# A change to a kernel

A Trainium2 kernel in raw Bass. Each change is traced through the code before it is run; then its result is given, and at the end why.

## The inputs

From the reference program:

~~~python
kernel_name = 'mk_gnn_preln_d1_gnn_r64_5bf248'
_drawn_inputs = setup_inputs
def setup_inputs(seed: int=0):
    np.random.seed(seed)
    _w = jnp.asarray
    def _rec_inputs():
        import jax
        import jax.numpy as jnp
        _gk = jax.random.key(seed)
        x = -0.0002117 + 1 * jax.random.normal(jax.random.fold_in(_gk, 1), (50000, 256), jnp.float32)
        src = jax.random.randint(jax.random.fold_in(_gk, 2), (25000,), 0, 50000, jnp.int32)
        dst = jnp.minimum((50000 * jax.random.uniform(jax.random.fold_in(_gk, 3), (25000,)) ** 2.0).astype(jnp.int32), 49999)
        _o = jnp.argsort(dst, stable=True)
        src = src[_o]
        dst = dst[_o]
        edge_weight = jax.random.uniform(jax.random.fold_in(_gk, 12), (25000,), jnp.float32, 0.0, 0.999998)
        edge_weight_n2 = jax.random.uniform(jax.random.fold_in(_gk, 13), (25000,), jnp.float32, 0.0, 0.999998)
        return (x, src, dst, edge_weight, edge_weight_n2)
    x, src, dst, edge_weight, edge_weight_n2 = _rec_inputs()
    def _L0_gnn_setup():
        import jax, jax.numpy as jnp
        import numpy as np
        N_NODES = 100000
        N_EDGES = 12500
        DIM = 256
        EPS = 1e-05
        key = jax.random.key(seed)
        ks = jax.random.split(key, 12)
        H = DIM
        s = 1.0 / np.sqrt(H)
        s2 = 1.0 / np.sqrt(2 * H)
        return {'feat': jax.random.normal(ks[0], (N_NODES, DIM), dtype=jnp.float32), 'src': jax.random.randint(ks[1], (N_EDGES,), 0, N_NODES, dtype=jnp.int32), 'dst': jax.random.randint(ks[2], (N_EDGES,), 0, N_NODES, dtype=jnp.int32), 'iw': jax.random.uniform(ks[3], (N_EDGES,), dtype=jnp.float32), 'ow': jax.random.uniform(ks[4], (N_EDGES,), dtype=jnp.float32), 'gamma': jnp.ones((DIM,), jnp.float32), 'beta': jnp.zeros((DIM,), jnp.float32), 'W_in': jax.random.uniform(ks[5], (H, H), jnp.float32, -s, s), 'b_in': jax.random.uniform(ks[6], (H,), jnp.float32, -s, s), 'W_out': jax.random.uniform(ks[7], (H, H), jnp.float32, -s, s), 'b_out': jax.random.uniform(ks[8], (H,), jnp.float32, -s, s), 'W_x2i': jax.random.uniform(ks[9], (2 * H, 2 * H), jnp.float32, -s2, s2), 'b_x2i': jax.random.uniform(ks[10], (2 * H,), jnp.float32, -s2, s2), 'W_h2h': jax.random.uniform(ks[11], (H, 2 * H), jnp.float32, -s, s)}
    _L0_gnn_all = _L0_gnn_setup()
    _L0_gnn_in = {k: v for k, v in _L0_gnn_all.items() if k in ('gamma', 'beta', 'W_in', 'b_in', 'W_out', 'b_out', 'W_x2i', 'b_x2i', 'W_h2h')}
    del _L0_gnn_all
    return {'x': x, 'src': src, 'dst': dst, 'edge_weight': edge_weight, 'edge_weight_n2': edge_weight_n2, 'L0_gnn_gamma': _L0_gnn_in['gamma'], 'L0_gnn_beta': _L0_gnn_in['beta'], 'L0_gnn_W_in': _L0_gnn_in['W_in'], 'L0_gnn_b_in': _L0_gnn_in['b_in'], 'L0_gnn_W_out': _L0_gnn_in['W_out'], 'L0_gnn_b_out': _L0_gnn_in['b_out'], 'L0_gnn_W_x2i': _L0_gnn_in['W_x2i'], 'L0_gnn_b_x2i': _L0_gnn_in['b_x2i'], 'L0_gnn_W_h2h': _L0_gnn_in['W_h2h']}
def setup_inputs(seed=0):
    import zlib
    import numpy as np
    out = dict(_drawn_inputs(seed))
    spreads = {'L0_gnn_gamma': (1.0, 0.2), 'L0_gnn_beta': (0.0, 0.1)}
    factors = {'edge_weight': 3.547,
     'edge_weight_n2': 3.508,
     'L0_gnn_b_in': 8.0,
     'L0_gnn_b_out': 8.0,
     'L0_gnn_b_x2i': 6.216}
    for name, (base, spread) in spreads.items():
        noise = np.random.default_rng([zlib.crc32(name.encode()), seed]).standard_normal(out[name].shape)
        drawn = base * np.exp(spread * noise) if base else spread * noise
        out[name] = jnp.asarray(drawn.astype(out[name].dtype))
    for name, factor in factors.items():
        out[name] = (out[name] * factor).astype(out[name].dtype)
    return out
~~~

## The kernel

This version passes the check below. Parts that the changes do not touch are left out, as marked.

~~~python
from contextlib import ExitStack
import concourse.bass as bass
from concourse import mybir
import numpy as np
F32 = mybir.dt.float32
F32R = mybir.dt.float32r
I32 = mybir.dt.int32
U32 = mybir.dt.uint32
ALU = mybir.AluOpType
ACT = mybir.ActivationFunctionType
P = 128
EPS = 1e-5
SLOTS = 4
IN, OUT = 0, 1
def value(engine, n):
    return n if isinstance(n, int) else engine.to_reg(n)
def before(engine, sem, step, lag, per=1):
    if not (isinstance(step, int) and step < lag):
        engine.wait_ge(sem, (step - lag + 1) * per)
def build(nc, x, src, dst, w_in_edge, w_out_edge, gamma, beta, W_in, b_in, W_out, b_out, W_x2i, b_x2i, W_h2h, out):
    N, D = x.shape
    E = src.shape[0]
    H2 = W_h2h.shape[1]
    KC = D // P
    ROWS = 4
    GROUP = P * ROWS
    FULL = N // GROUP
    REST = N - FULL * GROUP
    REST_ROWS = -(-REST // P)
    REST_P = REST // REST_ROWS
    GROUPS = FULL + 1
    BODIES = FULL // SLOTS
    assert 0 < REST and REST % (16 * REST_ROWS) == 0 and FULL - BODIES * SLOTS == 1 and KC == 2 and H2 == 2 * D
    TILES = -(-E // P)
    LAST_E = E - (TILES - 1) * P
    assert TILES % SLOTS == 0 and P < TILES <= 2 * P and 0 < LAST_E < P
    DUMMY = N
    PAD_ROW = N + 2 * P
    PRE_PER_P = -(-(PAD_ROW + 1) // P)
    PRE_ROWS = PRE_PER_P * P
    CLEARS = 2 * BODIES
    CLEAR = PRE_PER_P // CLEARS
    CLEARS_AHEAD = 4
    REST_CLEARS = [(r, min(CLEAR, PRE_PER_P - r)) for r in range(CLEARS * CLEAR, PRE_PER_P, CLEAR)]
    assert CLEARS % CLEARS_AHEAD == 0 and len(REST_CLEARS) <= CLEARS_AHEAD
    pre = nc.dram_tensor("pre_gates", [PRE_ROWS, H2], F32).ap()
    pre_by_p = pre.rearrange("(p r) f -> p (r f)", p=P)
    x_full = x[0:FULL * GROUP, :].rearrange("(g p r) f -> p g (r f)", p=P, r=ROWS)
    x_rest = x[FULL * GROUP:N, :].rearrange("(p r) f -> p (r f)", r=REST_ROWS)
    out_full = out[0:FULL * GROUP, :].rearrange("(g p r) f -> p g (r f)", p=P, r=ROWS)
    out_rest = out[FULL * GROUP:N, :].rearrange("(p r) f -> p (r f)", r=REST_ROWS)
    pre_full = pre[0:FULL * GROUP, :].rearrange("(g p r) f -> p g (r f)", p=P, r=ROWS)
    pre_rest = pre[FULL * GROUP:N, :].rearrange("(p r) f -> p (r f)", r=REST_ROWS)
    ctx = ExitStack()
    with ctx:
        def sb(name, shape, dt=F32):
            return ctx.enter_context(nc.sbuf_tensor(name, shape, dt))
        def sem(name):
            return ctx.enter_context(nc.semaphore(name))
# ... lines 60 to 76 left out
        M = sb("M", [P, 2, KC, H2])
# ... lines 78 to 93 left out
        xs = sb("xs", [P, SLOTS, ROWS, D])
        hs = sb("hs", [P, SLOTS, ROWS, D])
# ... lines 96 to 100 left out
        ln_mv = sb("ln_mv", [P, SLOTS, ROWS, 2])
        ln_std = sb("ln_std", [P, SLOTS, ROWS])
        ln_r = sb("ln_r", [P, GROUPS, ROWS])
        ln_b = sb("ln_b", [P, GROUPS, ROWS])
        col_stats = sb("col_stats", [P, KC, GROUPS, 6])
# ... lines 106 to 128 left out
        s4 = sb("s4", [4, SLOTS, 2, P], F32R)
        pres = sb("pres", [P, SLOTS, ROWS, H2])
        pres_flat = pres[:, :, :, :].rearrange("p b r f -> p (b r f)")
        zeros = pres_flat[:, 0:CLEAR * H2]
        NEW = pres_flat.shape[1] - 2 * SLOTS * H2
        assert CLEAR * H2 <= NEW
        pre_new = [[pres_flat[:, NEW + (d * SLOTS + b) * H2:NEW + (d * SLOTS + b + 1) * H2] for b in range(SLOTS)] for d in range(2)]
        hT_hi, hT_lo = gT_hi, gT_lo
        bank = [ctx.enter_context(nc.psum_tensor(f"bank{i}", [P, 512], F32)) for i in range(8)]
        hT_ps1 = [[bank[2 * s + c] for c in range(KC)] for s in range(2)]
        idx_ps = [bank[s][:, 0:2 * P].rearrange("p (d r) -> p d r", d=2) for s in range(2)]
        s_ps = [bank[s][0:4, 2 * P:4 * P] for s in range(2)]
        gT_ps = [bank[2 + s][:, :].rearrange("p (d c r) -> p d c r", d=2, c=KC) for s in range(2)]
        pre_ps = [[bank[4 + 2 * d + s] for s in range(2)] for d in range(2)]
        hT_ps3 = [bank[s][:, :].rearrange("p (j c r) -> p j c r", j=2, c=KC) for s in range(4)]
        node_ps = [bank[4 + j] for j in range(4)]
        def sems(names):
            return [sem(name) for name in names.split()]
        pool_const, pool_self, pads_set, edges_in, weights_in = sems("pool_const pool_self pads_set edges_in weights_in")
# ... lines 148 to 152 left out
        stats_ready, var_ready, std_ready, rstd_ready, ln_ready = sems("stats_ready var_ready std_ready rstd_ready ln_ready")
        h_ready, hT_ready, hT_used = sems("h_ready hT_ready hT_used")
# ... lines 155 to 165 left out
        node_in = [sem(f"node_in_{b}") for b in range(SLOTS)]
        out_stored = [sem(f"out_stored_{b}") for b in range(SLOTS)]
        h3_ready, h3T_ready, h3T_hi, h3T_lo, own_ready, gates_in, gates_ready = sems(
            "h3_ready h3T_ready h3T_hi h3T_lo own_ready gates_in gates_ready")
        bn_scaled, bn_h_ready, diff_ready, gated_ready, mixed, summed = sems(
            "bn_scaled bn_h_ready diff_ready gated_ready mixed summed")
        block = ctx.enter_context(nc.Block())
        def size(group):
            return (REST_P, REST_ROWS) if isinstance(group, int) and group == GROUPS - 1 else (P, ROWS)
        def over_groups(engine, step):
            for b in range(SLOTS):
                step(b, 0, b)
            with engine.Fori(1, BODIES) as i:
                for b in range(SLOTS):
                    step(i * SLOTS + b, i, b)
            for group in range(BODIES * SLOTS, GROUPS):
                step(group, BODIES, group % SLOTS)
        def over_tiles(engine, step):
            for t in range(2 * SLOTS):
                step(t, t // SLOTS, t % SLOTS)
            with engine.Fori(2, TILES // SLOTS - 1) as i:
                for b in range(SLOTS):
                    step(i * SLOTS + b, i, b)
            for t in range(TILES - SLOTS, TILES):
                step(t, t // SLOTS, t % SLOTS)
        def over_pairs(engine, step):
            for group in range(SLOTS):
                for q in range(2):
                    step(Pair(group, 0, group, q))
            with engine.Fori(1, BODIES - 1) as i:
                for b in range(SLOTS):
                    for q in range(2):
                        step(Pair(i * SLOTS + b, i, b, q))
            for group in range((BODIES - 1) * SLOTS, GROUPS):
                for q in range(2):
                    step(Pair(group, group // SLOTS, group % SLOTS, q))
        class Pair:
            def __init__(self, group, turn, slot, q):
                self.group, self.turn, self.slot, self.q = group, turn, slot, q
                self.parts, rows = size(group)
                self.j0, self.j1 = 2 * q, min(2 * q + 2, rows)
                self.rows = self.j1 - self.j0
                self.index = group * 2 + q
                self.buf = (2 * slot + q) % 4
                self.there = not isinstance(group, int) or 0 <= group < GROUPS
            def shifted(self, k):
                groups, q = divmod(self.q + k, 2)
                turns, slot = divmod(self.slot + groups, SLOTS)
                return Pair(self.group + groups, self.turn + turns, slot, q)
        LAST = Pair(GROUPS - 1, (GROUPS - 1) // SLOTS, (GROUPS - 1) % SLOTS, 1)
        def is_first(step):
            return isinstance(step, int) and step == 0
        def flat(ap):
            return ap.rearrange("p r f -> p (r f)")
        @block.sync
        def _(sp):
            sp.wait_ge(pads_set, 2)
            tail = TILES - 1 - P
            for a, rows in ((dst, edge_rows_i[:, 0]), (src, edge_rows_i[:, 1]),
                            (w_in_edge, edge_rows[:, 2]), (w_out_edge, edge_rows[:, 3])):
                sp.dma_start(rows[:, 0, :], a[0:P * P].rearrange("(t e) -> t e", e=P)).then_inc(edges_in, 16)
                sp.dma_start(rows[0:tail, 1, :],
                             a[P * P:(TILES - 1) * P].rearrange("(t e) -> t e", e=P)).then_inc(edges_in, 16)
                sp.dma_start(rows[tail:tail + 1, 1, 0:LAST_E],
                             a[(TILES - 1) * P:E].rearrange("(t e) -> t e", t=1)).then_inc(edges_in, 16)
            def load1(group, turn, b):
                before(sp, h_ready, group, SLOTS)
                n_p, n_r = size(group)
                if n_p == P:
                    sp.dma_start(flat(xs[:, b]), x_full[:, bass.ds(group, 1), :].rearrange("p a f -> p (a f)")).then_inc(x_in[b], 16)
                else:
                    sp.dma_start(flat(xs[0:n_p, b, 0:n_r]), x_rest).then_inc(x_in[b], 16)
            over_groups(sp, load1)
            sp.wait_ge(h_ready, GROUPS)
            sp.wait_ge(scattered, 32 * TILES)
            def load3(group, turn, b):
                before(sp, out_stored[b], turn, 1, 16)
                n_p, n_r = size(group)
                if n_p == P:
                    sp.dma_start(flat(xs[:, b]), x_full[:, bass.ds(group, 1), :].rearrange("p a f -> p (a f)")).then_inc(node_in[b], 16)
                    sp.dma_start(flat(pres[:, b]), pre_full[:, bass.ds(group, 1), :].rearrange("p a f -> p (a f)")).then_inc(node_in[b], 16)
                else:
                    sp.dma_start(flat(xs[0:n_p, b, 0:n_r]), x_rest).then_inc(node_in[b], 16)
                    sp.dma_start(flat(pres[0:n_p, b, 0:n_r]), pre_rest).then_inc(node_in[b], 16)
            def store3(group, b):
                sp.wait_ge(summed, group * 2 + 2)
                n_p, n_r = size(group)
                if n_p == P:
                    sp.dma_start(out_full[:, bass.ds(group, 1), :].rearrange("p a f -> p (a f)"), flat(xs[:, b])).then_inc(out_stored[b], 16)
                else:
                    sp.dma_start(out_rest, flat(xs[0:n_p, b, 0:n_r])).then_inc(out_stored[b], 16)
            AHEAD = SLOTS - 1
            for group in range(AHEAD):
                load3(group, 0, group)
            for group in range(SLOTS):
                load3(group + AHEAD, (group + AHEAD) // SLOTS, (group + AHEAD) % SLOTS)
                store3(group, group)
            with sp.Fori(1, BODIES - 1) as i:
                for b in range(SLOTS):
                    load3(i * SLOTS + (b + AHEAD), i + (b + AHEAD) // SLOTS, (b + AHEAD) % SLOTS)
                    store3(i * SLOTS + b, b)
            for group in range((BODIES - 1) * SLOTS, GROUPS):
                if group + AHEAD < GROUPS:
                    load3(group + AHEAD, (group + AHEAD) // SLOTS, (group + AHEAD) % SLOTS)
                store3(group, group % SLOTS)
            for b in range(SLOTS):
                sp.wait_ge(out_stored[b], 16 * len(range(b, GROUPS, SLOTS)))
        @block.gpsimd
        def _(pool):
            nc.gpsimd.memset(ident[:], 0.0)
            nc.gpsimd.memset(earlier[:], 1.0)
            nc.gpsimd.iota(iota_i[:], pattern=[[P, 2]], base=0, channel_multiplier=1).then_inc(pool_self, 1)
            pool.wait_ge(pool_self, 1)
            nc.gpsimd.affine_select(out=ident[:], in_=ident[:], compare_op=ALU.not_equal, fill=1.0, base=0,
                                    pattern=[[-1, P]], channel_multiplier=1)
            nc.gpsimd.affine_select(out=earlier[:], in_=earlier[:], compare_op=ALU.is_gt, fill=0.0, base=0,
                                    pattern=[[-1, P]], channel_multiplier=1)
            nc.gpsimd.memset(ones[:], 1.0).then_inc(pool_const, 1)
            nc.gpsimd.memset(zeros, 0.0).then_inc(zeros_set, 1)
            pool.dma_start(Wmsg[:, IN], W_in.rearrange("(c p) n -> p c n", p=P)).then_inc(weights_in, 16)
            pool.dma_start(Wmsg[:, OUT], W_out.rearrange("(c p) n -> p c n", p=P)).then_inc(weights_in, 16)
# ... lines 287 to 303 left out
            def gather(t, b):
                before(pool, g_ready, t, SLOTS)
                nc.gpsimd.tensor_copy(gidx[:, b, :], gather_cols[:, bass.ds(t, 1), :].rearrange("p a d -> p (a d)")).then_inc(gidx_ready, 1)
                copied = value(pool, t + 1)
                pool.wait_ge(edge_tables, 1)
                pool.wait_ge(gidx_ready, copied)
                for d in range(2):
                    nc.gpsimd.indirect_dma_start(
                        out=xg[d][b][:, :], out_offset=None, in_=x,
                        in_offset=bass.IndirectOffsetOnAxis(ap=gidx[:, b, d:d + 1], axis=0)).then_inc(gathered[b], 16)
            def scatter(t, b):
                pool.wait_ge(rows_u_ready, t + 1)
                pool.wait_ge(pre_in_saved, t + 1)
                pool.wait_ge(pre_out_saved, t + 1)
                if is_first(t):
                    for k in range(CLEARS_AHEAD):
                        pool.wait_ge(pre_cleared[k], 16 * (CLEARS // CLEARS_AHEAD + (k < len(REST_CLEARS))))
                else:
                    added = value(pool, t * 32)
                    pool.wait_ge(edge_tables, 1)
                    pool.wait_ge(scattered, added)
                for d in range(2):
                    nc.gpsimd.indirect_dma_start(
                        out=pre, out_offset=bass.IndirectOffsetOnAxis(ap=rows_u[d][b][:, 0:1], axis=0),
                        in_=pre_new[d][b][:, :], in_offset=None, compute_op=ALU.add).then_inc(scattered, 16)
            pool.wait_ge(edge_tables, 1)
            for t in range(SLOTS):
                gather(t, t)
            def tile(t, turn, b):
                scatter(t, b)
                if not (isinstance(t, int) and t + SLOTS >= TILES):
                    gather(t + SLOTS, b)
            over_tiles(pool, tile)
            def normalize(p):
                pool.wait_ge(h3T_ready, p.index + 1)
                h = hs[0:p.parts, p.slot, p.j0:p.j1, :]
                nc.gpsimd.tensor_tensor(h, h, A_rows[0:p.parts, 0:p.rows, :], ALU.mult).then_inc(bn_scaled, 1)
                pool.wait_ge(bn_scaled, p.index + 1)
                nc.gpsimd.tensor_tensor(h, h, C_rows[0:p.parts, 0:p.rows, :], ALU.add).then_inc(bn_h_ready, 1)
            def finish(p):
                pool.wait_ge(mixed, p.index + 1)
                xr = xs[0:p.parts, p.slot, p.j0:p.j1, :]
                nc.gpsimd.tensor_tensor(xr, xr, hs[0:p.parts, p.slot, p.j0:p.j1, :], ALU.add).then_inc(summed, 1)
            def pair(p):
                if p.shifted(1).there:
                    normalize(p.shifted(1))
                if p.shifted(-3).there:
                    finish(p.shifted(-3))
            normalize(Pair(0, 0, 0, 0))
            over_pairs(pool, pair)
            for k in (-2, -1, 0):
                finish(LAST.shifted(k))
        @block.scalar
        def _(act):
            act.wait_ge(pads_set, 1)
            act.wait_ge(M_ready, 2 * KC)
            def relu_rows(group, b, j0, j1):
                n_p, _ = size(group)
                for j in range(j0, j1):
                    ins = nc.scalar.activation(hs[0:n_p, b, j, :], xs[0:n_p, b, j, :], ACT.Relu,
                                               bias=ln_b[0:n_p, bass.ds(group, 1), j], scale=ln_r[0:n_p, bass.ds(group, 1), j])
                return ins
            def nodes1(group, turn, b):
                n_p, n_r = size(group)
                act.wait_ge(var_ready, group + 1)
                nc.scalar.activation(ln_std[0:n_p, b, 0:n_r], ln_mv[0:n_p, b, 0:n_r, 1], ACT.Sqrt,
                                     bias=eps_col[0:n_p, :]).then_inc(std_ready, 1)
                act.wait_ge(ln_ready, group + 1)
                before(act, hT_ready, group, SLOTS)
                relu_rows(group, b, 0, n_r).then_inc(h_ready, 1)
            over_groups(act, nodes1)
            act.wait_ge(bn_var, 1)
            nc.scalar.activation(bn_std[:], bn_mv[:, :, 1], ACT.Sqrt, bias=eps_col[:]).then_inc(bn_std_ready, 1)
            def save_in(t, b):
                act.wait_ge(pre_in_ready, t + 1)
                before(act, scattered, t, SLOTS, 32)
                before(act, pre_out_ready, t, SLOTS)
                nc.scalar.copy(pre_new[IN][b][:, :], pre_ps[IN][b % 2][:, :]).then_inc(pre_in_saved, 1)
            def save_out(t, b):
                act.wait_ge(pre_out_ready, t + 1)
                before(act, scattered, t, SLOTS, 32)
                nc.scalar.copy(pre_new[OUT][b][:, :], pre_ps[OUT][b % 2][:, :]).then_inc(pre_out_saved, 1)
            def tile(t, turn, b):
                act.wait_ge(evar_ready, t + 1)
                nc.scalar.activation(e_std[:, b, :], e_mv[:, b, :, 1], ACT.Sqrt, bias=eps_col[:]).then_inc(estd_ready, 1)
                act.wait_ge(eln_ready, t + 1)
                before(act, gT_ready, t, SLOTS)
                for d in range(2):
# ... lines 392 to 394 left out
                if not (isinstance(t, int) and t < 2):
                    save_out(t - 2, (b - 2) % SLOTS)
                act.wait_ge(gT_ready, t + 1)
                before(act, projected, t, SLOTS)
                nc.scalar.copy(gT_hi[:, b], gT_ps[b % 2])
                nc.scalar.copy(s_hi[:, b].rearrange("p d r -> p (d r)"), s_ps[b % 2]).then_inc(gT_hi_ready, 1)
                if not is_first(t):
                    save_in(t - 1, (b - 1) % SLOTS)
            over_tiles(act, tile)
            save_out(TILES - 2, (TILES - 2) % SLOTS)
            save_in(TILES - 1, (TILES - 1) % SLOTS)
            save_out(TILES - 1, (TILES - 1) % SLOTS)
            def relu3(p):
                act.wait_ge(node_in[p.slot], p.turn * 32 + 32)
                before(act, summed, p.index, 2 * SLOTS)
                relu_rows(p.group, p.slot, p.j0, p.j1).then_inc(h3_ready, 1)
            def save_hi(p):
                act.wait_ge(h3T_ready, p.index + 1)
                before(act, own_ready, p.index, 4)
                nc.scalar.copy(hT_hi[:, p.buf, 0:p.rows, :, 0:p.parts], hT_ps3[p.buf][:, 0:p.rows, :, 0:p.parts]).then_inc(h3T_hi, 1)
            def tanh(p):
                act.wait_ge(gates_in, p.index + 1)
                gates = pres[0:p.parts, p.slot, p.j0:p.j1, :]
                nc.scalar.activation(gates, gates, ACT.Tanh).then_inc(gates_ready, 1)
            def pair(p):
                if p.shifted(4).there:
                    relu3(p.shifted(4))
                if p.shifted(1).there:
                    save_hi(p.shifted(1))
                if p.shifted(-1).there:
                    tanh(p.shifted(-1))
            for k in range(4):
                relu3(Pair(0, 0, 0, 0).shifted(k))
            save_hi(Pair(0, 0, 0, 0))
            over_pairs(act, pair)
            tanh(LAST)
        @block.vector
        def _(dve):
            v = nc.vector
            own = [0]
            def link(ins):
                own[0] += 1
                ins.then_inc(dve_self, 1)
                dve.wait_ge(dve_self, own[0])
            v.memset(eps_col[:], EPS).then_inc(pads_set, 1)
            v.memset(edge_rows_i[:], PAD_ROW)
# ... lines 441 to 458 left out
            for d in range(2):
                dve.wait_ge(WT_ready, d + 1)
                v.tensor_copy(WmsgT[:, d], bank[2 + d][:, :].rearrange("p (c n) -> p c n", c=KC)).then_inc(WT_saved, 1)
            for d in range(2):
                for c in range(KC):
                    dve.wait_ge(M_ready, d * KC + c + 1)
                    v.tensor_copy(M[:, d, c, :], bank[4 + d * KC + c][:, :]).then_inc(M_saved, 1)
            def columns(group, b):
                n_p, n_r = size(group)
                dve.wait_ge(hT_ready, group + 1)
                for c in range(KC):
                    ins = v.bn_stats(col_stats[:, c, bass.ds(group, 1), :].rearrange("p a s -> p (a s)"), hT_ps1[b % 2][c][:, 0:n_r * n_p])
                ins.then_inc(hT_used, 1)
            def nodes1(group, turn, b):
                n_p, n_r = size(group)
                dve.wait_ge(x_in[b], turn * 16 + 16)
                for j in range(n_r):
                    ins = v.bn_stats(ln_stats[0:n_p, b, j, :], xs[0:n_p, b, j, :])
                ins.then_inc(stats_ready, 1)
                done = value(dve, group + 1)
                dve.wait_ge(pool_const, 1)
                dve.wait_ge(stats_ready, done)
                for j in range(n_r):
                    ins = v.bn_aggr(ln_mv[0:n_p, b, j, :], ln_stats[0:n_p, b, j, :])
                ins.then_inc(var_ready, 1)
                if not is_first(group):
                    columns(group - 1, b - 1)
                dve.wait_ge(std_ready, group + 1)
                r = ln_r[0:n_p, bass.ds(group, 1), 0:n_r].rearrange("p a j -> p (a j)")
                v.reciprocal(r, ln_std[0:n_p, b, 0:n_r]).then_inc(rstd_ready, 1)
                dve.wait_ge(rstd_ready, group + 1)
                v.scalar_tensor_tensor(ln_b[0:n_p, bass.ds(group, 1), 0:n_r].rearrange("p a j -> p (a j)"),
                                       ln_mv[0:n_p, b, 0:n_r, 0], -1.0, r, ALU.mult, ALU.mult).then_inc(ln_ready, 1)
            over_groups(dve, nodes1)
            columns(GROUPS - 1, (GROUPS - 1) % SLOTS)
            dve.wait_ge(hT_used, GROUPS)
            for c in range(KC):
                ins = v.bn_aggr(bn_mv[:, c, :], col_stats[:, c].rearrange("p g s -> p (g s)"))
            ins.then_inc(bn_var, 1)
            dve.wait_ge(weights_in, 14 * 16)
            dve.wait_ge(bn_std_ready, 1)
            link(v.reciprocal(bn_rstd[:], bn_std[:]))
            link(v.tensor_tensor(bn_A[:], gb[:, 0], bn_rstd[:], ALU.mult))
            link(v.tensor_tensor(bn_t[:], bn_mv[:, :, 0], bn_A[:], ALU.mult))
# ... lines 503 to 509 left out
            def halved(to, frm, scale):
                v.tensor_scalar(to[:, 0:D], frm[:, 0:D], scale, 0.5, ALU.mult, ALU.mult)
                link(v.tensor_scalar(to[:, D:H2], frm[:, D:H2], scale, None, ALU.mult))
# ... lines 513 to 530 left out
            def stage(t, b):
                v.tensor_copy(cols[:, b, :], edge_cols[:, bass.ds(t, 1), :].rearrange("p a k -> p (a k)")).then_inc(cols_ready, 1)
            def save_lo(t, b):
                dve.wait_ge(gT_hi_ready, t + 1)
                v.tensor_tensor(gT_lo[:, b], gT_ps[b % 2], gT_hi[:, b].bitcast(F32), ALU.subtract)
                v.scalar_tensor_tensor(s4[:, b].rearrange("p d r -> p (d r)"), s_hi[:, b].bitcast(F32).rearrange("p d r -> p (d r)"), row_masks[0:4, 1:2],
                                       s_ps[b % 2], ALU.mult, ALU.add).then_inc(gT_lo_ready, 1)
            def tile(t, turn, b):
                s = b % 2
                if not (isinstance(t, int) and t + 1 >= TILES):
                    stage(t + 1, (b + 1) % SLOTS)
                dve.wait_ge(gathered[b], turn * 32 + 32)
                for d in range(2):
                    ins = v.bn_stats(e_stats[:, b, d, :], xg[d][b][:, :])
                ins.then_inc(estats_ready, 1)
                done = value(dve, t + 1)
                dve.wait_ge(pool_const, 1)
                dve.wait_ge(estats_ready, done)
                for d in range(2):
                    ins = v.bn_aggr(e_mv[:, b, d, :], e_stats[:, b, d, :])
# ... lines 551 to 559 left out
                for d in range(2):
                    ins = v.tensor_scalar(merge[:, b, d, :], idx_ps[s][:, d, :], cols[:, b, d:d + 1], cols[:, b, 2 + d:3 + d],
                                          ALU.is_equal, ALU.mult)
                    if d == 0:
                        dve.wait_ge(dups_ready, t + 1)
                        v.scalar_tensor_tensor(kept[:, b, :], dups[:, b, :], 0.0, shift[:, b, :], ALU.is_gt, ALU.mult).then_inc(kept_ready, 1)
                ins.then_inc(merge_ready, 1)
                dve.wait_ge(kept_ready, t + 1)
# ... lines 568 to 575 left out
                dve.wait_ge(cross_ready, t + 1)
                v.scalar_tensor_tensor(moved2[:, b, :], taken[:, b, :], 0.0, moved[:, b, :], ALU.is_gt, ALU.mult).then_inc(moved2_ready, 1)
                dve.wait_ge(erstd_ready, t + 1)
                v.scalar_tensor_tensor(e_b[:, b, :], e_mv[:, b, :, 0], -1.0, e_r[:, b, :], ALU.mult, ALU.mult).then_inc(eln_ready, 1)
                before(dve, scattered, t, SLOTS, 32)
                v.tensor_copy(rows_u[OUT][b][:], rows_f[:, b, OUT:OUT + 1])
                dve.wait_ge(moved2_ready, t + 1)
                v.tensor_tensor(rows_u[IN][b][:], moved2[:, b, :], rows_f[:, b, IN:IN + 1], ALU.add).then_inc(rows_u_ready, 1)
                if not is_first(t):
                    save_lo(t - 1, (b - 1) % SLOTS)
# ... lines 586 to 588 left out
            def save_lo3(p):
                dve.wait_ge(h3T_hi, p.index + 1)
                v.tensor_tensor(hT_lo[:, p.buf, 0:p.rows, :, 0:p.parts], hT_ps3[p.buf][:, 0:p.rows, :, 0:p.parts],
                                hT_hi[:, p.buf, 0:p.rows, :, 0:p.parts].bitcast(F32), ALU.subtract).then_inc(h3T_lo, 1)
            def add_own(p):
                dve.wait_ge(own_ready, p.index + 1)
                for j in range(p.j0, p.j1):
                    sums = pres[0:p.parts, p.slot, j, :]
                    ins = v.tensor_tensor(sums, sums, node_ps[j][0:p.parts, :], ALU.add)
                ins.then_inc(gates_in, 1)
            def mix(p):
                h = hs[0:p.parts, p.slot, p.j0:p.j1, :]
                gate, new = pres[0:p.parts, p.slot, p.j0:p.j1, 0:D], pres[0:p.parts, p.slot, p.j0:p.j1, D:H2]
                dve.wait_ge(gates_ready, p.index + 1)
                dve.wait_ge(bn_h_ready, p.index + 1)
                v.tensor_tensor(h, h, new, ALU.subtract).then_inc(diff_ready, 1)
                dve.wait_ge(diff_ready, p.index + 1)
                v.scalar_tensor_tensor(h, gate, 1.0, h, ALU.add, ALU.mult).then_inc(gated_ready, 1)
                dve.wait_ge(gated_ready, p.index + 1)
                v.scalar_tensor_tensor(h, h, 0.5, new, ALU.mult, ALU.add).then_inc(mixed, 1)
            def pair(p):
                if p.shifted(1).there:
                    save_lo3(p.shifted(1))
                if p.shifted(-1).there:
                    add_own(p.shifted(-1))
                if p.shifted(-2).there:
                    mix(p.shifted(-2))
            dve.wait_ge(node_in[0], 32)
            save_lo3(Pair(0, 0, 0, 0))
            over_pairs(dve, pair)
# ... lines 619 to 622 left out
        def _(pe):
            mm, transpose = nc.tensor.matmul, nc.tensor.transpose
            pe.wait_ge(pool_const, 1)
            pe.wait_ge(rows_ready, 1)
            for blk in range(2):
                w = (P, TILES - P)[blk]
                for k in range(4):
                    ins = transpose(bank[blk][:, k * P:k * P + w], edge_rows[0:w, k, blk, :], ident[0:w, 0:w])
                ins.then_inc(edgeT_ready, 1)
            pe.wait_ge(weights_in, 14 * 16)
            for d in range(2):
                for c2 in range(KC):
# ... lines 635 to 638 left out
            for d in range(2):
                pe.wait_ge(WT_saved, d + 1)
                for c1 in range(KC):
                    for c2 in range(KC):
                        ins = mm(bank[4 + d * KC + c1][:, :], WmsgT[:, d, c2, c1 * P:(c1 + 1) * P], Wx[:, d, c2, :],
                                 start=(c2 == 0), stop=(c2 == KC - 1))
                    ins.then_inc(M_ready, 1)
            pe.wait_ge(edge_tables, 1)
            pe.wait_ge(M_saved, 2 * KC)
            def nodes1(group, turn, b):
                n_p, n_r = size(group)
                pe.wait_ge(h_ready, group + 1)
                before(pe, hT_used, group, 2)
                for c in range(KC):
                    for j in range(n_r):
                        ins = transpose(hT_ps1[b % 2][c][:, j * n_p:(j + 1) * n_p], hs[0:n_p, b, j, c * P:(c + 1) * P],
                                        ident[0:n_p, 0:n_p])
                ins.then_inc(hT_ready, 1)
            over_groups(pe, nodes1)
            pe.wait_ge(bn_cols_ready, 1)
            for d in range(2):
                for c in range(KC):
                    mm(bank[d][0:4, :], col4[:, 0, c, :], M[:, d, c, :], start=(c == 0), stop=False)
                for c in range(KC):
                    ins = mm(bank[d][0:4, :], col4[:, 1 + d, c, :], Wx[:, d, c, :], start=False, stop=(c == KC - 1))
                ins.then_inc(vec_ready, 1)
            for c in range(KC):
                mm(bank[2][0:4, :], col4[:, 0, c, :], Wh[:, c, :], start=(c == 0), stop=False)
            mm(bank[2][0:4, :], ones[0:1, 0:4], bx_row[:], start=False, stop=True).then_inc(vec_ready, 1)
            for k in range(2):
                for c in range(KC):
                    ins = transpose(bank[3][:, k * D + c * P:k * D + (c + 1) * P], rep[:, k, c, :], ident[:])
            ins.then_inc(rows_T, 1)
            pe.wait_ge(weights_ready, 1)
            def exact3(to, left_hi, left_lo, right_hi, right_lo, first, last):
                mm(to, left_hi, right_hi, start=first, stop=False)
                mm(to, left_hi, right_lo, start=False, stop=False)
                return mm(to, left_lo, right_hi, start=False, stop=last)
            def spread_indices(t, b):
                pe.wait_ge(cols_ready, t + 1)
                before(pe, gT_lo_ready, t, 2)
                for d in range(2):
                    ins = transpose(idx_ps[b % 2][:, d, :], cols[:, b, d:d + 1].to_broadcast([P, P]), ident[:])
                ins.then_inc(idxT_ready, 1)
            def merge_rows(t, b):
                pe.wait_ge(g_ready, t + 1)
                pe.wait_ge(merge_ready, t + 1)
                before(pe, gT_lo_ready, t, 2)
                for d in range(2):
                    for c in range(KC):
                        mm(gT_ps[b % 2][:, d, c, :], g[:, b, d, c * P:(c + 1) * P], merge[:, b, d, :], start=True, stop=True)
                pe.wait_ge(cross_ready, t + 1)
                mm(s_ps[b % 2], ones[:, 0:4], merge[:, b].rearrange("p d r -> p (d r)"),
                   start=True, stop=True).then_inc(gT_ready, 1)
            def project(t, b):
                pe.wait_ge(gT_lo_ready, t + 1)
                for d, saved in ((IN, pre_in_saved), (OUT, pre_out_saved)):
                    before(pe, saved, t, 2)
                    to = pre_ps[d][b % 2][:, :]
                    for c in range(KC):
                        exact3(to, gT_hi[:, b, d, c, :], gT_lo[:, b, d, c, :], M_hi[:, d, c, :], M_lo[:, d, c, :], c == 0, False)
                    ins = mm(to, s4[:, b, d, :], const4[:, d, :], start=False, stop=(d == IN))
                    ins.then_inc(pre_in_ready if d == IN else projected, 1)
            def add_cross(t, b):
                pe.wait_ge(pre_in_saved, t + 1)
                pe.wait_ge(cross_ready, t + 1)
                mm(pre_ps[OUT][b % 2][:, :], cross[:, b, :], pre_new[IN][b][:, :], start=False, stop=True).then_inc(pre_out_ready, 1)
            def tile(t, turn, b):
                if not (isinstance(t, int) and t < 2):
                    add_cross(t - 2, (b - 2) % SLOTS)
                merge_rows(t, b)
                if not (isinstance(t, int) and t + 1 >= TILES):
                    spread_indices(t + 1, (b + 1) % SLOTS)
                if not is_first(t):
                    project(t - 1, (b - 1) % SLOTS)
# ... lines 714 to 717 left out
            add_cross(TILES - 1, (TILES - 1) % SLOTS)
            pe.wait_ge(gT_lo_ready, TILES)
            pe.wait_ge(pre_out_saved, TILES)
            def transpose_pair(p):
                pe.wait_ge(h3_ready, p.index + 1)
                before(pe, h3T_lo, p.index, 4)
                for j in range(p.j0, p.j1):
                    for c in range(KC):
                        ins = transpose(hT_ps3[p.buf][:, j - p.j0, c, 0:p.parts], hs[0:p.parts, p.slot, j, c * P:(c + 1) * P],
                                        ident[0:p.parts, 0:p.parts])
                ins.then_inc(h3T_ready, 1)
            def own_product(p):
                pe.wait_ge(h3T_lo, p.index + 1)
                before(pe, gates_in, p.index, 2)
                for j in range(p.j0, p.j1):
                    to = node_ps[j][0:p.parts, :]
                    mm(to, ones_r[0:2, 0:p.parts], const4[0:2, 2, :], start=True, stop=False)
                    for c in range(KC):
                        ins = exact3(to, hT_hi[:, p.buf, j - p.j0, c, 0:p.parts], hT_lo[:, p.buf, j - p.j0, c, 0:p.parts],
                                     Wh_hi[:, c, :], Wh_lo[:, c, :], False, c == KC - 1)
                ins.then_inc(own_ready, 1)
            def pair(p):
                if p.shifted(3).there:
                    transpose_pair(p.shifted(3))
                own_product(p)
            for k in range(3):
                transpose_pair(Pair(0, 0, 0, 0).shifted(k))
            over_pairs(pe, pair)
INPUTS = ["x", "src", "dst", "edge_weight", "edge_weight_n2", "L0_gnn_gamma", "L0_gnn_beta", "L0_gnn_W_in", "L0_gnn_b_in",
          "L0_gnn_W_out", "L0_gnn_b_out", "L0_gnn_W_x2i", "L0_gnn_b_x2i", "L0_gnn_W_h2h"]
def kernel(**inputs):
    import concourse.bacc as bacc
    from concourse.bass_utils import run_bass_kernel_spmd
    nc = bacc.Bacc("TRN2", target_bir_lowering=False, num_devices=1)
    arrays, aps = {}, []
    for name in INPUTS:
        a = np.ascontiguousarray(inputs[name])
        arrays[f"in_{name}"] = a
        aps.append(nc.dram_tensor(f"in_{name}", a.shape, mybir.dt.from_np(a.dtype), kind="ExternalInput").ap())
    x = inputs["x"]
    out = nc.dram_tensor("out", x.shape, F32, kind="ExternalOutput").ap()
# ... lines 759 to 762 left out
~~~

## The check

Each version is built for the chip and then run in the instruction-level simulator with its race detector on. The run must end, and the outputs must be finite and agree with the reference within bounds. A version can fail by a data race, a semaphore race, a deadlock, NaN or inf, wrong values, a read of memory that it has not written, or a refusal by the build. The simulator fills memory that was never written with NaN and refuses most reads of bytes that still belong to an earlier tile.

## Change 1, to the kernel above

~~~diff
--- before.py
+++ after.py
@@ -135,7 +135,7 @@
         pre_new = [[pres_flat[:, NEW + (d * SLOTS + b) * H2:NEW + (d * SLOTS + b + 1) * H2] for b in range(SLOTS)] for d in range(2)]
         hT_hi, hT_lo = gT_hi, gT_lo
         bank = [ctx.enter_context(nc.psum_tensor(f"bank{i}", [P, 512], F32)) for i in range(8)]
-        hT_ps1 = [[bank[2 * s + c] for c in range(KC)] for s in range(2)]
+        hT_ps1 = [[bank[2 * s + c] for c in range(KC)] for s in range(SLOTS)]
         idx_ps = [bank[s][:, 0:2 * P].rearrange("p (d r) -> p d r", d=2) for s in range(2)]
         s_ps = [bank[s][0:4, 2 * P:4 * P] for s in range(2)]
         gT_ps = [bank[2 + s][:, :].rearrange("p (d c r) -> p d c r", d=2, c=KC) for s in range(2)]
@@ -239,37 +239,14 @@
             sp.wait_ge(h_ready, GROUPS)
             sp.wait_ge(scattered, 32 * TILES)
             def load3(group, turn, b):
-                before(sp, out_stored[b], turn, 1, 16)
-                n_p, n_r = size(group)
-                if n_p == P:
-                    sp.dma_start(flat(xs[:, b]), x_full[:, bass.ds(group, 1), :].rearrange("p a f -> p (a f)")).then_inc(node_in[b], 16)
-                    sp.dma_start(flat(pres[:, b]), pre_full[:, bass.ds(group, 1), :].rearrange("p a f -> p (a f)")).then_inc(node_in[b], 16)
-                else:
-                    sp.dma_start(flat(xs[0:n_p, b, 0:n_r]), x_rest).then_inc(node_in[b], 16)
-                    sp.dma_start(flat(pres[0:n_p, b, 0:n_r]), pre_rest).then_inc(node_in[b], 16)
-            def store3(group, b):
-                sp.wait_ge(summed, group * 2 + 2)
-                n_p, n_r = size(group)
-                if n_p == P:
-                    sp.dma_start(out_full[:, bass.ds(group, 1), :].rearrange("p a f -> p (a f)"), flat(xs[:, b])).then_inc(out_stored[b], 16)
-                else:
-                    sp.dma_start(out_rest, flat(xs[0:n_p, b, 0:n_r])).then_inc(out_stored[b], 16)
-            AHEAD = SLOTS - 1
-            for group in range(AHEAD):
-                load3(group, 0, group)
-            for group in range(SLOTS):
-                load3(group + AHEAD, (group + AHEAD) // SLOTS, (group + AHEAD) % SLOTS)
-                store3(group, group)
-            with sp.Fori(1, BODIES - 1) as i:
-                for b in range(SLOTS):
-                    load3(i * SLOTS + (b + AHEAD), i + (b + AHEAD) // SLOTS, (b + AHEAD) % SLOTS)
-                    store3(i * SLOTS + b, b)
-            for group in range((BODIES - 1) * SLOTS, GROUPS):
-                if group + AHEAD < GROUPS:
-                    load3(group + AHEAD, (group + AHEAD) // SLOTS, (group + AHEAD) % SLOTS)
-                store3(group, group % SLOTS)
-            for b in range(SLOTS):
-                sp.wait_ge(out_stored[b], 16 * len(range(b, GROUPS, SLOTS)))
+                n_p, n_r = size(group)
+                for rows, full, rest, used in ((xs, x_full, x_rest, summed), (pres, pre_full, pre_rest, mixed)):
+                    before(sp, used, group, SLOTS, 2)
+                    if n_p == P:
+                        sp.dma_start(flat(rows[:, b]), full[:, bass.ds(group, 1), :].rearrange("p a f -> p (a f)")).then_inc(node_in[b], 16)
+                    else:
+                        sp.dma_start(flat(rows[0:n_p, b, 0:n_r]), rest).then_inc(node_in[b], 16)
+            over_groups(sp, load3)
         @block.gpsimd
         def _(pool):
             nc.gpsimd.memset(ident[:], 0.0)
@@ -342,8 +319,8 @@
                 nc.gpsimd.tensor_tensor(h, h, C_rows[0:p.parts, 0:p.rows, :], ALU.add).then_inc(bn_h_ready, 1)
             def finish(p):
                 pool.wait_ge(mixed, p.index + 1)
-                xr = xs[0:p.parts, p.slot, p.j0:p.j1, :]
-                nc.gpsimd.tensor_tensor(xr, xr, hs[0:p.parts, p.slot, p.j0:p.j1, :], ALU.add).then_inc(summed, 1)
+                h = hs[0:p.parts, p.slot, p.j0:p.j1, :]
+                nc.gpsimd.tensor_tensor(h, h, xs[0:p.parts, p.slot, p.j0:p.j1, :], ALU.add).then_inc(summed, 1)
             def pair(p):
                 if p.shifted(1).there:
                     normalize(p.shifted(1))
@@ -368,10 +345,14 @@
                 act.wait_ge(var_ready, group + 1)
                 nc.scalar.activation(ln_std[0:n_p, b, 0:n_r], ln_mv[0:n_p, b, 0:n_r, 1], ACT.Sqrt,
                                      bias=eps_col[0:n_p, :]).then_inc(std_ready, 1)
+                if not is_first(group):
+                    relu1(group - 1, (b - 1) % SLOTS)
+            def relu1(group, b):
                 act.wait_ge(ln_ready, group + 1)
                 before(act, hT_ready, group, SLOTS)
-                relu_rows(group, b, 0, n_r).then_inc(h_ready, 1)
+                relu_rows(group, b, 0, size(group)[1]).then_inc(h_ready, 1)
             over_groups(act, nodes1)
+            relu1(GROUPS - 1, (GROUPS - 1) % SLOTS)
             act.wait_ge(bn_var, 1)
             nc.scalar.activation(bn_std[:], bn_mv[:, :, 1], ACT.Sqrt, bias=eps_col[:]).then_inc(bn_std_ready, 1)
             def save_in(t, b):
@@ -406,7 +387,7 @@
             save_out(TILES - 1, (TILES - 1) % SLOTS)
             def relu3(p):
                 act.wait_ge(node_in[p.slot], p.turn * 32 + 32)
-                before(act, summed, p.index, 2 * SLOTS)
+                before(act, out_stored[p.slot], p.turn, 1, 16)
                 relu_rows(p.group, p.slot, p.j0, p.j1).then_inc(h3_ready, 1)
             def save_hi(p):
                 act.wait_ge(h3T_ready, p.index + 1)
@@ -416,18 +397,33 @@
                 act.wait_ge(gates_in, p.index + 1)
                 gates = pres[0:p.parts, p.slot, p.j0:p.j1, :]
                 nc.scalar.activation(gates, gates, ACT.Tanh).then_inc(gates_ready, 1)
+            def store(group, b):
+                act.wait_ge(summed, group * 2 + 2)
+                n_p, n_r = size(group)
+                if n_p == P:
+                    act.dma_start(out_full[:, bass.ds(group, 1), :].rearrange("p a f -> p (a f)"), flat(hs[:, b])).then_inc(out_stored[b], 16)
+                else:
+                    act.dma_start(out_rest, flat(hs[0:n_p, b, 0:n_r])).then_inc(out_stored[b], 16)
             def pair(p):
-                if p.shifted(4).there:
-                    relu3(p.shifted(4))
                 if p.shifted(1).there:
                     save_hi(p.shifted(1))
                 if p.shifted(-1).there:
                     tanh(p.shifted(-1))
-            for k in range(4):
+                done = p.shifted(-4)
+                if done.q == 1 and done.there:
+                    store(done.group, done.slot)
+                if p.shifted(LEAD).there:
+                    relu3(p.shifted(LEAD))
+            LEAD = 2
+            for k in range(LEAD):
                 relu3(Pair(0, 0, 0, 0).shifted(k))
             save_hi(Pair(0, 0, 0, 0))
             over_pairs(act, pair)
             tanh(LAST)
+            for k in (-2, 0):
+                store(LAST.shifted(k).group, LAST.shifted(k).slot)
+            for b in range(SLOTS):
+                act.wait_ge(out_stored[b], 16 * len(range(b, GROUPS, SLOTS)))
         @block.vector
         def _(dve):
             v = nc.vector
@@ -467,14 +463,27 @@
                 n_p, n_r = size(group)
                 dve.wait_ge(hT_ready, group + 1)
                 for c in range(KC):
-                    ins = v.bn_stats(col_stats[:, c, bass.ds(group, 1), :].rearrange("p a s -> p (a s)"), hT_ps1[b % 2][c][:, 0:n_r * n_p])
+                    ins = v.bn_stats(col_stats[:, c, bass.ds(group, 1), :].rearrange("p a s -> p (a s)"), hT_ps1[b][c][:, 0:n_r * n_p])
                 ins.then_inc(hT_used, 1)
+            def factor(group, b):
+                n_p, n_r = size(group)
+                dve.wait_ge(std_ready, group + 1)
+                v.reciprocal(ln_r[0:n_p, bass.ds(group, 1), 0:n_r].rearrange("p a j -> p (a j)"),
+                             ln_std[0:n_p, b, 0:n_r]).then_inc(rstd_ready, 1)
+            def offset(group, b):
+                n_p, n_r = size(group)
+                dve.wait_ge(rstd_ready, group + 1)
+                v.scalar_tensor_tensor(ln_b[0:n_p, bass.ds(group, 1), 0:n_r].rearrange("p a j -> p (a j)"), ln_mv[0:n_p, b, 0:n_r, 0], -1.0,
+                                       ln_r[0:n_p, bass.ds(group, 1), 0:n_r].rearrange("p a j -> p (a j)"), ALU.mult, ALU.mult).then_inc(ln_ready, 1)
             def nodes1(group, turn, b):
                 n_p, n_r = size(group)
+                last = (b - 1) % SLOTS
                 dve.wait_ge(x_in[b], turn * 16 + 16)
                 for j in range(n_r):
                     ins = v.bn_stats(ln_stats[0:n_p, b, j, :], xs[0:n_p, b, j, :])
                 ins.then_inc(stats_ready, 1)
+                if not is_first(group):
+                    factor(group - 1, last)
                 done = value(dve, group + 1)
                 dve.wait_ge(pool_const, 1)
                 dve.wait_ge(stats_ready, done)
@@ -482,14 +491,13 @@
                     ins = v.bn_aggr(ln_mv[0:n_p, b, j, :], ln_stats[0:n_p, b, j, :])
                 ins.then_inc(var_ready, 1)
                 if not is_first(group):
-                    columns(group - 1, b - 1)
-                dve.wait_ge(std_ready, group + 1)
-                r = ln_r[0:n_p, bass.ds(group, 1), 0:n_r].rearrange("p a j -> p (a j)")
-                v.reciprocal(r, ln_std[0:n_p, b, 0:n_r]).then_inc(rstd_ready, 1)
-                dve.wait_ge(rstd_ready, group + 1)
-                v.scalar_tensor_tensor(ln_b[0:n_p, bass.ds(group, 1), 0:n_r].rearrange("p a j -> p (a j)"),
-                                       ln_mv[0:n_p, b, 0:n_r, 0], -1.0, r, ALU.mult, ALU.mult).then_inc(ln_ready, 1)
+                    offset(group - 1, last)
+                if not (isinstance(group, int) and group < 2):
+                    columns(group - 2, (b - 2) % SLOTS)
             over_groups(dve, nodes1)
+            factor(GROUPS - 1, (GROUPS - 1) % SLOTS)
+            offset(GROUPS - 1, (GROUPS - 1) % SLOTS)
+            columns(GROUPS - 2, (GROUPS - 2) % SLOTS)
             columns(GROUPS - 1, (GROUPS - 1) % SLOTS)
             dve.wait_ge(hT_used, GROUPS)
             for c in range(KC):
@@ -648,10 +656,10 @@
             def nodes1(group, turn, b):
                 n_p, n_r = size(group)
                 pe.wait_ge(h_ready, group + 1)
-                before(pe, hT_used, group, 2)
+                before(pe, hT_used, group, SLOTS)
                 for c in range(KC):
                     for j in range(n_r):
-                        ins = transpose(hT_ps1[b % 2][c][:, j * n_p:(j + 1) * n_p], hs[0:n_p, b, j, c * P:(c + 1) * P],
+                        ins = transpose(hT_ps1[b][c][:, j * n_p:(j + 1) * n_p], hs[0:n_p, b, j, c * P:(c + 1) * P],
                                         ident[0:n_p, 0:n_p])
                 ins.then_inc(hT_ready, 1)
             over_groups(pe, nodes1)
@@ -737,10 +745,10 @@
                                      Wh_hi[:, c, :], Wh_lo[:, c, :], False, c == KC - 1)
                 ins.then_inc(own_ready, 1)
             def pair(p):
-                if p.shifted(3).there:
-                    transpose_pair(p.shifted(3))
+                if p.shifted(1).there:
+                    transpose_pair(p.shifted(1))
                 own_product(p)
-            for k in range(3):
+            for k in range(1):
                 transpose_pair(Pair(0, 0, 0, 0).shifted(k))
             over_pairs(pe, pair)
 INPUTS = ["x", "src", "dst", "edge_weight", "edge_weight_n2", "L0_gnn_gamma", "L0_gnn_beta", "L0_gnn_W_in", "L0_gnn_b_in",
~~~

### Trace

1. The hunks, in order.
- `hT_ps1` grows from 2 to SLOTS = 4 bank pairs, so phase 1 uses banks 0 to 7.
- SP `load3` is now guarded by `summed` for `xs` and `mixed` for `pres`, and runs through `over_groups`. The stores and final waits leave SP.
- Pool `finish` writes `hs` instead of `xs`.
- ACT delays `relu1` by one group.
- ACT `relu3` waits on `out_stored`. ACT gains `store`, and LEAD goes from 4 to 2.
- DVE splits `nodes1` into `factor` and `offset` one group late, and `columns` two late.
- PE uses lag SLOTS on `hT_used`, and `transpose_pair` leads by 1 instead of 3.

2. Sizes. N = 50000 gives FULL = 97, REST = 336, REST_ROWS = 3, REST_P = 112, GROUPS = 98 and BODIES = 24. `over_groups` runs groups 0..3, then i = 1..23, then 96 (slot 0) and 97 (slot 1). `over_pairs` runs 0..3, then i = 1..22 (groups 4..91), then 92..97.

3. Banks 4 to 7 in phase 1. Slot 2 takes banks 4 and 5, slot 3 takes 6 and 7. Does `M` still sit there? M is written to `bank[4 + d * KC + c1]` and copied by DVE with `M_saved`. PE runs `pe.wait_ge(M_saved, 2 * KC)` before `nodes1`, which covers all four banks. Next use of 4 to 7 is `pre_ps`, after `bn_cols_ready` and `weights_ready`. DVE has by then passed `dve.wait_ge(hT_used, GROUPS)`. Some DVE lines between are left out, but the printed PE order holds.

4. Bank reuse. PE group 4 waits `hT_used >= 1`, so columns(0) has read banks 0 and 1. Group 50 (slot 2) waits for 47, so columns(46), slot 2, is done. DVE reads `hT_ps1[b][c]` with `(b - 2) % SLOTS`; for group 4 that is columns(2, 2), the bank pair PE filled for group 2. PE write and DVE read never share a bank, because a bank is rewritten only after its own columns count.

5. Could phase 1 deadlock? DVE nodes1(g) runs stats(g), factor(g-1), aggr(g), offset(g-1), columns(g-2). At g = 0: stats and aggr only. ACT nodes1(0) does the Sqrt, giving `std_ready` = 1. At g = 1 DVE factor(0) waits 1, then aggr(1) gives `var_ready` = 2 and offset(0) gives `ln_ready` = 1. ACT Sqrt(1), then relu1(0) waits `ln_ready >= 1`, giving `h_ready` = 1. At g = 2, columns(0) waits `hT_ready >= 1`, which PE group 0 supplies. At g = 4, SP needs `h_ready >= 1`, already given. At a middle g = 50, columns(48) needs relu1(48) in ACT nodes1(49), which needs offset(48) in DVE nodes1(49). All point backwards.

6. The end of phase 1. nodes1(97) does factor(96), offset(96), columns(95, 3). Then factor(97, 1), offset(97, 1), columns(96, 0), columns(97, 1) follow. ACT does relu1(97) before `act.wait_ge(bn_var, 1)`, so columns(97) can be met. Every group has one increment on each counter, with 98 on `hT_used`. `size(97)` gives 112 by 3, so the last column read is 336 wide.

7. Small buffers under the longer lag. `ln_std[b]` is rewritten by Sqrt(g) after `var_ready >= g+1`; factor(g-4) ran in nodes1(g-3), earlier on DVE. `ln_mv[b]` is read by offset(g-1) after `std_ready >= g`, itself behind `var_ready`, so the write by `bn_aggr` has landed. The rewrite of `ln_mv[b]` by aggr(g) comes after `std_ready >= g` in factor(g-1), covering the Sqrt(g-4) read. The offset's read of `ln_r` sits behind `dve.wait_ge(rstd_ready, group + 1)`, the same-engine wait the Trainium skill asks for in "VectorE: DVE Perf Modes". `ln_r` and `ln_b` have a column per group. relu1 for group 4 rewrites `hs[0]` after `hT_ready >= 1`.

8. SP loads in phase 3. For g = 4: xs waits `summed >= 2`, pres waits `mixed >= 2`. Readers of xs slot 0 are relu3 (ACT) and finish (Pool). Finish(0,1) follows mixed, gates and h3, so relu3 is behind it. Readers of `pres` are add_own, tanh and mix; the last mix instruction increments `mixed` after waiting on the two before it. finish does not touch `pres`. The first four loads follow `scattered >= 32 * TILES`, so the aliased `pre_new` is free: PE's `add_cross` read precedes `pre_out_ready`, save_out and the scatter.

9. Is `node_in[b]` ambiguous, two DMAs on one semaphore? The wait asks for the full 32 per turn. The next pair is issued only after `summed` for that slot's previous group, after both relu3 waits of it. DVE's `node_in[0]` wait of 32 also lies before its own mix(0), hence before a second load. No increment from a later turn can fill in.

10. Store from `hs`. Pool finish writes `h` in place, reading `xs`; both SBUF, legal for GpSimd. ACT store(g) waits `summed >= 2g+2`, both halves. relu3 of g+4 waits `out_stored[slot] >= 16 * turn`: for group 4, turn 1, 16. That is the full count of store(0), so the DMA has read `hs[0]`. The DMA section says only the full 16 means done, and that is what is waited. PE, DVE and Pool accesses of the old `hs` precede `summed`, so dropping relu3's direct `summed` wait loses nothing.

11. Do stores cover every group, and are they issued before waited on? At p = (2,1), done = (0,1), so store(0). relu3 of (4,0) is issued at p = (3,0), after it; that order is sound. In the loop, i = 1, b = 0: slot (0-2) mod 4 = 2, group 4-2 = 2. Final p = (97,1) stores 95. `LAST.shifted(-2)` is group 96, LAST is 97. The final waits ask 25, 25, 24, 24 times 16 for slots 0 to 3, matching 98 stores.

12. Phase 3 cycle at a middle index p. PE transpose(p+1) needs relu3(p+1), at the end of ACT pair(p-1). Before it ACT passes save_hi(p), which needs transpose(p) in PE pair(p-1); tanh(p-2), which needs add_own(p-2) in DVE pair(p-1) after save_lo3(p), fed by that save_hi(p); and store(p-5), which needs finish(p-5) in Pool pair(p-2). That Pool step follows normalize(p-1), fed by transpose(p-1). own_product(p-2), needed by add_own(p-2), lies in PE pair(p-2). Nothing points forward.

13. First trip: relu3(0), relu3(1), save_hi(0); PE transpose(0), then pair(0) transposes 1 and does own_product(0) after `h3T_lo >= 1`. DVE save_lo3(0) supplies that. Last trip: shifted(2) from group 97 gives 98, not there; tanh(LAST) needs add_own(LAST), and DVE's last lines are left out but unchanged.

14. PSUM in phase 3. transpose(p) waits `h3T_lo >= p-3` on bank index mod 4; own_product(p) waits `gates_in >= p-1`, so banks 4,5 or 6,7 were read by add_own(p-2). save_hi(p) waits `own_ready >= p-3` before reusing `hT_hi`. A shorter lead only tightens these.

15. Names: `relu1` and `LEAD` are closure names bound before the first call. `bass.ds(group - 2, 1)` has minimum 2 in the loop. The DMA on ACT is a plain fp32 copy, permitted there.

16. Forecast. No open fault remains. The riskiest new access is the ACT DMA read of `hs` against the next relu3, closed by `before(act, out_stored[p.slot], p.turn, 1, 16)`. Next come the new banks 4 to 7, closed by the `M_saved` wait. The remainder of risk is in left-out lines. The version is expected to pass.

Verdict before the run: it passes the check (chance of passing: 88 in 100).

### Result

The version passed the check.

## Why change 1 passed

A near version deadlocked:

~~~text
DeadlockException: Deadlock detected!
simulate(): machine quiescent with 13 timeline(s) still parked — deadlock:
  Core 0: ACT waits for an instruction of its own.
  The program has branches, so an instruction said to be still to come may never run.
  Core 0: ACT is stuck at I-1483 (Activation, kernel.py:340): out_stored_0 (Sem170) is 0 and must be >= 16. ACT I-1486 (DMACopy, kernel.py:404) would add 16, but comes 2 instructions after this wait, on the same engine; 3 more instructions would add to it.
[cut]
~~~

From that version to this one:

~~~diff
--- before.py
+++ after.py
@@ -410,10 +410,10 @@
                 if p.shifted(-1).there:
                     tanh(p.shifted(-1))
-                if p.shifted(LEAD).there:
-                    relu3(p.shifted(LEAD))
                 done = p.shifted(-4)
                 if done.q == 1 and done.there:
                     store(done.group, done.slot)
-            LEAD = 3
+                if p.shifted(LEAD).there:
+                    relu3(p.shifted(LEAD))
+            LEAD = 2
             for k in range(LEAD):
                 relu3(Pair(0, 0, 0, 0).shifted(k))
@@ -746,8 +746,8 @@
                 ins.then_inc(own_ready, 1)
             def pair(p):
-                if p.shifted(2).there:
-                    transpose_pair(p.shifted(2))
+                if p.shifted(1).there:
+                    transpose_pair(p.shifted(1))
                 own_product(p)
-            for k in range(2):
+            for k in range(1):
                 transpose_pair(Pair(0, 0, 0, 0).shifted(k))
             over_pairs(pe, pair)
~~~

The easiest place to break is ACT waiting for a DMA that ACT itself must issue. `relu3` overwrites `hs` after `before(act, out_stored[p.slot], p.turn, 1, 16)`, and only ACT's `store` increments `out_stored`. The code and the message decide the rule: ACT takes its instructions in order, so the store must be issued before the wait for it.

Number the pairs group * 2 + q. Pair 8, group 4 in slot 0, is the first that waits for `out_stored_0` at 16. `store(0)` is issued in `pair(5)`, where `shifted(-4)` gives pair 1. With LEAD = 2, `relu3` of pair 8 is issued in `pair(6)`, one step later.

In the near version LEAD = 3 put that `relu3` in `pair(5)`, ahead of the store block. The message matches: ACT stuck at an Activation, `out_stored_0` 0 and needing 16, with the DMACopy later on the same engine.

The diff both moves `relu3` behind the store and lowers LEAD. By the code either one alone puts `store(0)` ahead of that wait; not run separately. `store(0)` can proceed in `pair(5)`: it needs `summed` at 2, from Pool's `finish` of pair 1 in its `pair(4)`, and DVE's `mix` of pair 1 in its `pair(3)`.

On a chip. No chip run of this version is shown, and a pass in the simulator leaves that open.

The trace in hindsight. The forecast was right. Step 11 decided it: it put `store(0)` at p = (2,1) and the waiting `relu3` of (4,0) at p = (3,0), the order the near version broke. Step 12 followed the same chain at a middle index, with store(p-5) in ACT `pair(p-1)`. Step 10 gave the full count of 16 that protects `hs`. Step 13 left the tail of the DVE block open because its last lines are left out, and step 3 noted left-out DVE lines between the uses of banks 4 to 7; the pass settles both for the simulator only.

To carry over. When a store moves onto the engine that also waits for its completion before reusing the buffer, compute the step in which the first store is issued and the step of the first wait for it, and check which comes first in the loop body when they coincide.
